# A change to a kernel

A Trainium2 kernel in Tile for eight cores. Each change is traced through the code before it is run; then its result is given, and at the end why.

## The inputs

From the reference program:

~~~python
kernel_name = 'mk_audio_tower_d1_tok_audfeat1024_r4_31e672'
~~~

The reference program's inputs, by name, type and shape, before any split over the cores:

~~~text
x: bfloat16 [32, 375, 80]
L0_tok_W1: bfloat16 [640, 256]
L0_tok_b1: bfloat16 [256]
L0_tok_W2: bfloat16 [256, 256]
L0_tok_b2: bfloat16 [256]
L0_tok_gamma: bfloat16 [256]
L0_tok_beta: bfloat16 [256]
L0_attn_kernel: bfloat16 [3, 16, 256, 64]
L0_attn_WO: bfloat16 [1, 1024, 256]
L0_ffn_shared_up: bfloat16 [1, 256, 1024]
L0_ffn_shared_down: bfloat16 [1, 1024, 256]
L0_ffn_routed_up: bfloat16 [8, 256, 1024]
L0_ffn_routed_down: bfloat16 [8, 1024, 256]
L0_ffn_router_w: bfloat16 [256, 8]
~~~

## The kernel

This version passes the check below.

~~~python
from contextlib import ExitStack
import concourse.bass as bass
import concourse.tile as tile
from concourse import mybir
from concourse.replica_groups import get_cc_xor_peer_info
BF = mybir.dt.bfloat16
F32 = mybir.dt.float32
ACT = mybir.ActivationFunctionType
ALU = mybir.AluOpType
AX = mybir.AxisListType
B, S, H, D = 4, 93, 16, 64
T = B * S
SB, NO = 96, 5
NB = 8 + NO
NS = 8 * SB + 64 * NO
NCH = (NS + 127) // 128
OFFS = [b * SB if b < 8 else 8 * SB + (b - 8) * 64 for b in range(NB + 1)]
PARTS = [(0, 192), (192, 320), (512, 256), (768, NS - 768)]
LINES = [(0, 512), (512, NS - 512)]
SG_AT = {8: (0,), 9: (1, 2), 10: (3, 4), 11: (5, 6), 12: (7, 8)}
SY_AT = {4: (0,), 5: (1,), 6: (2,), 7: (3,), 8: (4,), 9: (5,), 11: (6,)}
COMBINE_AT = {9: (0,), 10: (1, 2), 11: (3, 4), 12: (5, 6)}
GATED_AT = {5: (0,), 6: (1, 2), 7: (3, 4), 8: (5,)}
ST_DVE = (1, 3, 5, 7)
COPY_AT = {5: (3,)}
F16 = mybir.dt.float16
I32 = mybir.dt.int32
TT = 124
EPS = 1e-5
GROUPS = [list(range(8))]
def input_shard_spec():
    return {"x": (("core_a", "core_b", "hbm"), None, None)}
LIMIT = 40.0
def sync_dep(tc, inst, on, kind=mybir.DependencyClass.Sync):
    tc.add_manual_dep(inst.ins, on.ins.name, mybir.DependencyInfo(kind, mybir.DependencyReason.DATA), reason="order")
def kernel(tc, ins, outs):
    nc = tc.nc
    out = outs[0]
    with (
        tc.sbuf_pool(name="w", bufs=1) as wp,
        tc.sbuf_pool(name="s", bufs=1) as sp,
    ):
        es = ExitStack()
        ep = es.enter_context(tc.sbuf_pool(name="e", bufs=1))
        x = ins["x"]
        xs = ep.tile([94, B, 320], BF, name="xs", tag="t_d", bufs=1)
        nc.vector.memset(xs[64:94, :, 240:320], 0.0)
        nc.sync.dma_start(out=xs[0:93, :, :], in_=x[:, 0:372, :].rearrange("b (j f) d -> j b (f d)", f=4))
        CH = [(0, 107), (107, 107), (214, 106)]
        w1 = ep.tile([107, 3, 2, 256], BF, name="w1")
        W1 = ins["L0_tok_W1"].rearrange("(h r) n -> r h n", h=2)
        vec = ep.tile([4, 256], BF, name="vec")
        w2 = ep.tile([128, 2, 256], BF, name="w2")
        for c, (o, n) in enumerate(CH):
            (nc.sync if c == 1 else nc.scalar).dma_start(out=w1[0:n, c, :, :], in_=W1[o:o + n])
        nc.sync.dma_start(out=xs[93:94, :, 0:240], in_=x[:, 372:375, :].rearrange("b f d -> b (f d)").unsqueeze(0))
        for i, nm in enumerate(["L0_tok_b1", "L0_tok_b2", "L0_tok_gamma", "L0_tok_beta"]):
            (nc.scalar if i < 2 else nc.sync).dma_start(out=vec[i:i + 1, :], in_=ins[nm].rearrange("(a p) -> a p", a=1))
        nc.sync.dma_start(out=w2[:], in_=ins["L0_tok_W2"].rearrange("(k p) n -> p k n", p=128))
        nc.scalar.preload_act_table_set("natural_log_exp_and_others")
        wqk = ep.tile([128, 2, 2, 1024], BF, name="wqk")
        wqkv = ep.tile([128, 3, 16, 2, 64], BF, name="wqkv")
        wo = wp.tile([128, 8, 256], BF, name="wo")
        rw = wp.tile([128, 2, 8], BF, name="rw")
        up0 = wp.tile([128, 2, 1024], BF, name="up0")
        dn0 = wp.tile([128, 8, 256], BF, name="dn0")
        wr = wp.tile([128, 8, 4096], BF, name="wr")
        for i in range(3):
            nc.sync.dma_start(out=wqkv[:, i].rearrange("p h k d -> p h (k d)"),
                              in_=ins["L0_attn_kernel"][i].rearrange("h (p k) d -> p h (k d)", k=2))
        def late_loads(after):
            wov = ins["L0_attn_WO"][0].rearrange("(d p two) m -> two d p m", two=2, p=8)
            ds = [nc.sync.dma_start(out=wo[t * 64:(t + 1) * 64, :, :], in_=wov[t]) for t in range(2)]
            ds.append(nc.sync.dma_start(out=rw[:], in_=ins["L0_ffn_router_w"].rearrange("(k p) e -> p k e", p=128)))
            for e in range(9):
                us = ins["L0_ffn_shared_up"][0] if e == 0 else ins["L0_ffn_routed_up"][e - 1]
                dd = ins["L0_ffn_shared_down"][0] if e == 0 else ins["L0_ffn_routed_down"][e - 1]
                ds.append(nc.sync.dma_start(out=up0[:] if e == 0 else wr[:, e - 1, 0:2048].rearrange("p (k f) -> p k f", k=2),
                                            in_=us.rearrange("(k p) f -> p k f", p=128)))
                ds.append(nc.sync.dma_start(out=dn0[:] if e == 0 else wr[:, e - 1, 2048:4096].rearrange("p (k m) -> p k m", k=8),
                                            in_=dd.rearrange("(k p) m -> p k m", p=128)))
            for d in ds:
                sync_dep(tc, d, after)
        identf = wp.tile([128, 128], F32, name="identf")
        nc.gpsimd.memset(identf[:], 0.0)
        nc.gpsimd.affine_select(out=identf[:], in_=identf[:], compare_op=ALU.not_equal, fill=1.0, base=0,
                                pattern=[[-1, 128]], channel_multiplier=1)
        ident = wp.tile([128, 128], BF, name="ident")
        nc.vector.tensor_copy(ident[:], identf[:])
        ones = wp.tile([128, 128], BF, name="ones")
        nc.vector.memset(ones[:], 1.0)
        onesm = wp.tile([128, 128], BF, name="onesm")
        nc.vector.memset(onesm[:], 1.0 / 256)
        onesf = wp.tile([128, 1], F32, name="onesf")
        nc.vector.memset(onesf[:], 1.0)
        onesff = wp.tile([128, 128], F32, name="onesff")
        nc.vector.memset(onesff[:], 1.0)
        mhalf = wp.tile([128, 2], F32, name="mhalf")
        nc.vector.memset(mhalf[:], -0.5)
        epsc = wp.tile([128, 1], F32, name="epsc")
        nc.vector.memset(epsc[:], EPS)
        seli = wp.tile([32, 4], I32, name="seli")
        nc.gpsimd.iota(seli[:], [[-1, 4]], base=4, channel_multiplier=1)
        sel = wp.tile([32, 4], F32, name="sel")
        nc.vector.tensor_scalar(out=seli[:], in0=seli[:], scalar1=3, scalar2=None, op0=ALU.bitwise_and)
        nc.vector.tensor_scalar(out=sel[:], in0=seli[:], scalar1=0.0, scalar2=0.125, op0=ALU.is_equal, op1=ALU.mult)
        iotaS = wp.tile([128, NS], F16, name="iotaS")
        io8 = wp.tile([128, 8], F32, name="io8")
        io96 = wp.tile([128, 2, 8], F32, name="io96")
        io64 = wp.tile([128, 5], F32, name="io64")
        iob = wp.tile([1, NO], F32, name="iob")
        tri = wp.tile([128, 128], BF, name="tri")
        v = ep.tile([93, B, 16, 65], BF, name="v")
        def more_constants():
            nc.gpsimd.memset(v[:, :, :, 64:65], 1.0)
            nc.gpsimd.iota(iotaS[:], [[1, NS]], base=1, channel_multiplier=0, allow_small_or_imprecise_dtypes=True)
            nc.gpsimd.iota(io8[:], [[1, 8]], base=0, channel_multiplier=0, allow_small_or_imprecise_dtypes=True)
            for i in range(2):
                nc.gpsimd.iota(io96[:, i, :], [[SB, 8]], base=i, channel_multiplier=0, allow_small_or_imprecise_dtypes=True)
            nc.gpsimd.iota(io64[:], [[64, 5]], base=SB, channel_multiplier=0, allow_small_or_imprecise_dtypes=True)
            nc.gpsimd.iota(iob[:], [[1, NO]], base=0, channel_multiplier=0, allow_small_or_imprecise_dtypes=True)
            nc.gpsimd.memset(tri[:], 1.0)
            nc.gpsimd.affine_select(out=tri[:], in_=tri[:], compare_op=ALU.is_gt, fill=0.0, base=0,
                                    pattern=[[1, 128]], channel_multiplier=-1)
        more_constants()
        wsq = ep.tile([128, 2], F32, name="wsq")
        junk = ep.tile([128, 2048], BF, name="junk", tag="t_a", bufs=1)
        xT = ep.tile([107, 3, B, 94], BF, name="xT", tag="t_c", bufs=1)
        hhi = sp.tile([128, 2, T], BF, name="hhi")
        hlo = sp.tile([128, 2, T], BF, name="hlo")
        xn = sp.tile([128, 2, T], BF, name="xn")
        with tc.psum_pool(name="p1", bufs=1) as pp:
            pwm = pp.tile([128, 128], F32, name="pwm")
            def warm(n, after=None):
                for _ in range(n):
                    mm = nc.tensor.matmul(pwm[:], ones[:], ones[:], start=True, stop=True)
                    if after is not None:
                        sync_dep(tc, mm, after)
            warm(42)
            for c, (o, n) in enumerate(CH):
                pt = pp.tile([107, B, 94], BF, name="pt", bufs=2)
                for b in range(B):
                    nc.tensor.transpose(pt[0:n, b, :], xs[:, b, o:o + n], ident[0:94, 0:94])
                (nc.vector.tensor_copy if c != 1 else nc.scalar.copy)(xT[0:n, c, :, :], pt[0:n, :, :])
            pv = pp.tile([128, 4, 4], BF, name="pv", tag="sm")
            for m in range(2):
                nc.tensor.transpose(pv[:, m, :], vec[:, m * 128:(m + 1) * 128], ident[0:4, 0:4])
                nc.tensor.transpose(pv[:, 2 + m, :], vec[:, m:256:2], ident[0:4, 0:4])
            vecT = sp.tile([128, 4, 4], F32, name="vecT")
            nc.vector.tensor_copy(vecT[:], pv[:])
            h1f = ep.tile([128, 2, T], F32, name="h1f", tag="t_b", bufs=1)
            h1h = ep.tile([128, 2, T], BF, name="h1h", tag="t_e", bufs=1)
            h1l = ep.tile([128, 2, T], BF, name="h1l", tag="t_f", bufs=1)
            for m in range(2):
                ph = pp.tile([128, T], F32, name="ph", bufs=2)
                i = 0
                for c, (o, n) in enumerate(CH):
                    for hf in range(2):
                        nc.tensor.matmul(ph[:].rearrange("p (b s) -> p b s", b=B),
                                         w1[0:n, c, hf, m * 128:(m + 1) * 128],
                                         xT[0:n, c, :, hf:hf + 93], start=i == 0, stop=i == 5)
                        i += 1
                nc.scalar.activation(h1f[:, m, :], ph[:], ACT.Relu, bias=vecT[:, m, 0:1])
                nc.vector.tensor_copy(h1h[:, m, :], h1f[:, m, :])
                nc.vector.tensor_tensor(h1l[:, m, :], h1f[:, m, :], h1h[:, m, :], ALU.subtract)
            h2 = ep.tile([128, 2, T], F32, name="h2")
            st6 = ep.tile([128, 2, 6], F32, name="st6")
            mv = ep.tile([128, 2, 2], F32, name="mv")
            msm = ep.tile([128, 2], F32, name="msm")
            phs = [pp.tile([128, T], F32, name="ph", bufs=2) for m in range(2)]
            for m in range(2):
                ph = phs[m]
                i = 0
                for src in (h1h, h1l):
                    for k in range(2):
                        mm = nc.tensor.matmul(ph[:], w2[:, k, m:256:2], src[:, k, :], start=i == 0, stop=i == 3)
                        i += 1
                rl = nc.scalar.activation(h2[:, m, :], ph[:], ACT.Relu, bias=vecT[:, 2 + m, 1:2])
                nc.vector.bn_stats(st6[:, m, :], h2[:, m, :])
                nc.vector.bn_aggr(mv[:, m, :], st6[:, m, :])
            nc.vector.tensor_tensor(msm[:], mv[:, :, 0], mv[:, :, 0], ALU.mult)
            nc.vector.tensor_tensor(mv[:, :, 1], mv[:, :, 1], msm[:], ALU.add)
            ps4 = pp.tile([4, 128], F32, name="ps4", tag="sm")
            nc.tensor.transpose(ps4[:], mv[:].rearrange("p a b -> p (a b)"), identf[:])
            mine = ep.tile([4, 128], F32, name="mine")
            mi = nc.vector.tensor_copy(mine[:], ps4[:])
            every = ep.tile([32, 128], F32, name="every")
            with tc.collective(replica_groups=GROUPS, shared_outs=[every[:]], sems=1) as cc:
                (recv,) = cc.sems
                inc = cc.remote_dma_broadcast_einops(every[:], mine[:], remote_sem=recv, repeat="R p f -> S (R p) f")
                cc.wait_inc(recv, inc, acquire=[every[:]])
            for i in range(2):
                for k in range(2):
                    cpy = nc.vector.tensor_copy(wqk[:, i, k, :].rearrange("p (h d) -> p h d", d=64), wqkv[:, i, :, k, :])
                    sync_dep(tc, cpy, mi, mybir.DependencyClass.NoSync)
            for i in range(2):
                sq = nc.scalar.activation(junk[:], wqkv[:, i].rearrange("p h k d -> p (h k d)"), ACT.Square, accum_out=wsq[:, i:i + 1])
                sync_dep(tc, sq, rl, mybir.DependencyClass.NoSync)
            warm(14, after=mi)
            pg = pp.tile([128, 2, 2], F32, name="pg", tag="sm")
            nc.tensor.matmul(pg[:].rearrange("p a b -> p (a b)"), every[:], sel[:], start=True, stop=True)
            g = ep.tile([128, 2, 2], F32, name="g")
            gi = nc.vector.tensor_copy(g[:], pg[:])
            late_loads(gi)
            warm(38, after=gi)
            var = ep.tile([128, 2], F32, name="var")
            ab = ep.tile([128, 2, 2], F32, name="ab")
            nc.vector.tensor_tensor(var[:], g[:, :, 0], g[:, :, 0], ALU.mult)
            nc.vector.tensor_tensor(var[:], g[:, :, 1], var[:], ALU.subtract)
            nc.scalar.activation(var[:], var[:], ACT.Ln, bias=epsc[:])
            nc.scalar.activation(var[:], var[:], ACT.Exp, scale=-0.5)
            nc.vector.tensor_tensor(ab[:, 0, :], var[:], vecT[:, 2:4, 2], ALU.mult)
            nc.vector.tensor_tensor(ab[:, 1, :], g[:, :, 0], ab[:, 0, :], ALU.mult)
            nc.vector.tensor_tensor(ab[:, 1, :], vecT[:, 2:4, 3], ab[:, 1, :], ALU.subtract)
            hT = ep.tile([128, 2, T], F32, name="hT", tag="t_b", bufs=1)
            hsq = ep.tile([128, 2, T], BF, name="hsq", tag="t_c", bufs=1)
            for m in range(2):
                nc.vector.tensor_scalar(out=hhi[:, m, :], in0=h2[:, m, :], scalar1=ab[:, 0, m:m + 1], scalar2=ab[:, 1, m:m + 1],
                                        op0=ALU.mult, op1=ALU.add)
            nc.scalar.activation(hsq[:, 0, :], h2[:, 0, :], ACT.Square, scale=ab[:, 0, 0:1], bias=ab[:, 1, 0:1])
            nc.vector.tensor_tensor(hsq[:, 1, :], hhi[:, 1, :], hhi[:, 1, :], ALU.mult)
            for m in range(2):
                if m == 0:
                    nc.scalar.activation(hT[:, m, :], h2[:, m, :], ACT.Identity, scale=ab[:, 0, m:m + 1], bias=ab[:, 1, m:m + 1])
                else:
                    nc.vector.tensor_scalar(out=hT[:, m, :], in0=h2[:, m, :], scalar1=ab[:, 0, m:m + 1], scalar2=ab[:, 1, m:m + 1],
                                            op0=ALU.mult, op1=ALU.add)
                nc.gpsimd.tensor_tensor(hlo[:, m, :], hT[:, m, :], hhi[:, m, :], ALU.subtract)
            pm = pp.tile([128, T], F32, name="pm")
            pq = pp.tile([128, T], F32, name="pq")
            for k in range(2):
                nc.tensor.matmul(pm[:], onesm[:], hhi[:, k, :], start=k == 0, stop=k == 1)
            for k in range(2):
                hq = nc.tensor.matmul(pq[:], onesm[:], hsq[:, k, :], start=k == 0, stop=k == 1)
            warm(34, after=hq)
            msq = ep.tile([128, T], F32, name="msq", tag="t_d", bufs=1)
            rstd = ep.tile([128, T], F32, name="rstd", tag="t_e", bufs=1)
            rstdb = ep.tile([128, T], BF, name="rstdb")
            cen = ep.tile([128, 2, T], BF, name="cen", tag="t_f", bufs=1)
            HV = [slice(0, 186), slice(186, 372)]
            for hs in HV:
                nc.scalar.activation(msq[:, hs], pm[:, hs], ACT.Square)
                nc.vector.tensor_tensor(rstd[:, hs], pq[:, hs], msq[:, hs], ALU.subtract)
                nc.scalar.activation(rstd[:, hs], rstd[:, hs], ACT.Ln, bias=epsc[:])
                nc.scalar.activation(rstdb[:, hs], rstd[:, hs], ACT.Exp, scale=-0.5)
            for m in range(2):
                nc.vector.tensor_tensor(cen[:, m, :], hT[:, m, :], pm[:], ALU.subtract)
            for hs in HV:
                nc.vector.tensor_tensor(xn[:, :, hs], cen[:, :, hs], rstdb[:, hs].unsqueeze(1).broadcast_to([128, 2, 186]), ALU.mult)
        flag = sp.tile([1, 1], F32, name="flag")
        fl2 = sp.tile([1, 1], I32, name="fl2")
        acc = sp.tile([128, 3, 256], F32, name="acc")
        allo = [sp.tile([128, 7, 256], BF, name=f"allo{t}") for t in range(3)]
        ob = sp.tile([128, 3, 256], BF, name="ob")
        xfb = sp.tile([128, 3, 256], BF, name="xfb")
        gs = sp.tile([128, 8, T], BF, name="gs")
        xf = sp.tile([128, 3, 256], F32, name="xf")
        oh = sp.tile([124, 3, 2, 8], F32, name="oh")
        ohs = sp.tile([124, 3, 2, 8], F32, name="ohs")
        mk = sp.tile([124, 3, 8], BF, name="mk")
        base1 = sp.tile([124, 3, 8], F32, name="base1")
        s1 = sp.tile([124, 3, 8], F32, name="s1")
        sl0 = sp.tile([124, 3, 2], F32, name="sl0")
        G = sp.tile([124, 3, NS], BF, name="G")
        def one_hot(part, t, sl):
            o, n = PARTS[part]
            ga = sp.tile([124, 576], BF, name="ga", bufs=3)
            gb = sp.tile([124, 576], BF, name="gb", bufs=3)
            nc.vector.tensor_scalar(out=ga[:, 0:n], in0=iotaS[0:124, o:o + n], scalar1=sl[:, t, 0:1], scalar2=None, op0=ALU.is_equal)
            nc.vector.tensor_scalar(out=gb[:, 0:n], in0=iotaS[0:124, o:o + n], scalar1=sl[:, t, 1:2], scalar2=None, op0=ALU.is_equal)
            nc.vector.tensor_tensor(G[:, t, o:o + n], ga[:, 0:n], gb[:, 0:n], ALU.add)
        xTh = sp.tile([128, 2, T], BF, name="xTh")
        lg = sp.tile([124, 3, 8], F32, name="lg")
        m8 = sp.tile([124, 3, 8], F32, name="m8")
        ix = sp.tile([124, 3, 8], mybir.dt.uint32, name="ix")
        def attn_tiles():
            return (ep.tile([128, 2, 8, T], BF, name="qk"), ep.tile([93, B, 1024], BF, name="an"), ep.tile([128, 8, T], BF, name="attnT", tag="t_a", bufs=1),
                    ep.tile([128, 2, T], BF, name="xTl"))
        TG = dict(ph="udA", pl="d")
        qk, an, attnT, xTl = attn_tiles()
        with tc.psum_pool(name="p2", bufs=1) as pp:
            def attn_pv(b, q, pT):
                for hv in range(2):
                    po = pp.tile([93, 2, 2, 65], F32, name="po", tag="A", bufs=3)
                    for j in range(2):
                        for par in range(2):
                            jj = q * 4 + hv * 2 + j
                            nc.tensor.matmul(po[:, j, par, :], pT[:, par, hv * 2 + j, :], v[:, b, jj * 2 + par, :], start=True, stop=True)
                    rc = ep.tile([93, 4], F32, name="rc", bufs=2)
                    pf = po[:].rearrange("p a b c -> p (a b) c")
                    nc.vector.reciprocal(rc[:], pf[:, :, 64])
                    h0 = q * 8 + hv * 4
                    nc.vector.tensor_tensor(an[:, b, h0 * 64:h0 * 64 + 256].rearrange("p (h d) -> p h d", d=64), pf[:, :, 0:64],
                                            rc[:].unsqueeze(2).broadcast_to([93, 4, 64]), ALU.mult)
            def attn_tr(b, p0=0, n=8):
                pt = pp.tile([128, 8, 94], BF, name="pt", tag="x", bufs=1)
                for p in range(p0, p0 + n):
                    nc.tensor.transpose(pt[:, p, 0:93], an[:, b, p * 128:(p + 1) * 128], ident[0:93, 0:93])
                nc.scalar.copy(attnT[:, p0:p0 + n, b * S:(b + 1) * S], pt[:, p0:p0 + n, 0:93])
            m2s, r2s, phs2, pxs = {}, {}, {}, {}
            def ln2_mm(t, lo=0, hi=12):
                ts = slice(t * TT, (t + 1) * TT)
                if lo == 0:
                    phs2[t] = pp.tile([124, 256], F32, name="ph", tag=TG["ph"][t], bufs=3 if TG["ph"][t] == "A" else 2)
                ph = phs2[t]
                for n in range(lo, hi):
                    if n < 4:
                        nc.tensor.matmul(ph[:, n % 2:256:2], (hhi if n < 2 else hlo)[:, n % 2, ts], ident[:], start=n == 0, stop=False)
                    else:
                        nc.tensor.matmul(ph[:], attnT[:, n - 4, ts], wo[:, n - 4, :], start=False, stop=n == 11)
            def ln2_stats(t):
                s6 = ep.tile([124, 6], F32, name="s6", bufs=2)
                m2 = m2s[t] = ep.tile([124, 2], F32, name="m2", bufs=3)
                r2 = r2s[t] = ep.tile([124, 1], F32, name="r2", bufs=3)
                nc.vector.bn_stats(s6[:], phs2[t][:])
                nc.vector.bn_aggr(m2[:], s6[:])
                nc.vector.tensor_scalar(out=r2[:], in0=m2[:, 1:2], scalar1=EPS, scalar2=None, op0=ALU.add)
                nc.gpsimd.tensor_tensor(r2[:], r2[:], mhalf[0:124, 0:1], ALU.pow)
            def ln2_xf(t):
                nc.vector.tensor_scalar(out=xf[0:124, t, :], in0=phs2[t][:], scalar1=m2s[t][:, 0:1], scalar2=r2s[t][:],
                                        op0=ALU.subtract, op1=ALU.mult)
                nc.scalar.copy(acc[0:124, t, :], phs2[t][:])
            def ln2_acc(t):
                nc.gpsimd.tensor_tensor(acc[0:124, t, :], acc[0:124, t, :], xf[0:124, t, :], ALU.add)
            def ln2_tr(t):
                ts = slice(t * TT, (t + 1) * TT)
                px = pp.tile([128, 2, TT], F32, name="px", tag="x", bufs=1)
                for k in range(2):
                    nc.tensor.transpose(px[:, k, :], xf[0:124, t, k * 128:(k + 1) * 128], identf[0:124, 0:124])
                nc.scalar.copy(xTh[:, :, ts], px[:])
                pxs[t] = px
            def ln2_xl(t):
                ts = slice(t * TT, (t + 1) * TT)
                nc.vector.tensor_tensor(xTl[:, :, ts], pxs[t][:], xTh[:, :, ts], ALU.subtract)
            def ln2_xb(t):
                nc.gpsimd.tensor_copy(xfb[0:124, t, :], xf[0:124, t, :])
            def ln2_lg(t):
                ts = slice(t * TT, (t + 1) * TT)
                pl = pp.tile([124, 8], F32, name="pl", tag=TG["pl"], bufs=3 if TG["pl"] == "A" else 2)
                i = 0
                for src in (xTh, xTl):
                    for k in range(2):
                        nc.tensor.matmul(pl[:], src[:, k, ts], rw[:, k, :], start=i == 0, stop=i == 3)
                        i += 1
                nc.vector.max(m8[:, t, :], pl[:])
                nc.vector.max_index(ix[:, t, :], m8[:, t, :], pl[:])
                return pl
            def keep_lg(t, pl):
                nc.scalar.copy(lg[:, t, :], pl[:])
            def project_qk():
                for j in range(8):
                    for i in range(2):
                        pq = pp.tile([128, T], F32, name="pq", tag="A", bufs=3)
                        for k in range(2):
                            nc.tensor.matmul(pq[:], wqk[:, i, k, j * 128:(j + 1) * 128], xn[:, k, :], start=k == 0, stop=k == 1)
                        (nc.vector.tensor_copy if i else nc.scalar.copy)(qk[:, i, j, :], pq[:])
            for t in range(3):
                nc.gpsimd.memset(allo[t][:], 0.0)
            project_qk()
            def v_half(b, j):
                pq = pp.tile([93, 512], F32, name="pvv", tag="A", bufs=3)
                for k in range(2):
                    nc.tensor.matmul(pq[:], xn[:, k, b * S:(b + 1) * S], wqkv[:, 2, 8 * j:8 * j + 8, k, :], start=k == 0, stop=k == 1)
                (nc.vector.tensor_copy if j else nc.scalar.copy)(v[:, b, 8 * j:8 * j + 8, 0:64], pq[:].rearrange("p (h d) -> p h d", d=64))
            lastexp = [None]
            scl = ep.tile([128, 1], F32, name="scl")
            def scores(b, q):
                bs = slice(b * S, (b + 1) * S)
                pss = [pp.tile([93, 512], F32, name=f"ps{par}", tag="ud"[par], bufs=2) for par in range(2)]
                for j in range(4):
                    for par in range(2):
                        rs = slice(par * 64, par * 64 + 64)
                        nc.tensor.matmul(pss[par][:, j * 93:j * 93 + 93], qk[rs, 1, q * 4 + j, bs], qk[rs, 0, q * 4 + j, bs],
                                         start=True, stop=True)
                pT = ep.tile([93, 2, 4, 93], BF, name="pT", bufs=3)
                for par in range(2):
                    lastexp[0] = nc.scalar.activation(pT[:, par].rearrange("p b c -> p (b c)"), pss[par][:, 0:372], ACT.Exp, scale=scl[0:93, :])
                return pT
            pw = pp.tile([128, 2], F32, name="pw", tag="x", bufs=1)
            nc.tensor.matmul(pw[:], onesff[:], wsq[:], start=True, stop=True)
            nrm = ep.tile([128, 2], F32, name="nrm")
            nc.vector.tensor_copy(nrm[:], pw[:])
            nc.vector.tensor_tensor(nrm[:, 0:1], nrm[:, 0:1], nrm[:, 1:2], ALU.mult)
            nc.vector.tensor_scalar(out=scl[:], in0=nrm[:, 0:1], scalar1=(LIMIT * 256 / 1.05) ** 2, scalar2=1.0 / 65536,
                                    op0=ALU.is_le, op1=ALU.mult)
            nc.vector.tensor_scalar(out=flag[:], in0=nrm[0:1, 0:1], scalar1=(LIMIT * 256 / 1.05) ** 2, scalar2=None, op0=ALU.is_gt)
            pTs = {}
            v_half(0, 0)
            for i in range(8):
                b, q = i // 2, i % 2
                pTs[i] = scores(b, q)
                if i < 7:
                    v_half((i + 1) // 2, (i + 1) % 2)
                if i in (3, 5, 7):
                    attn_tr(b - 1)
                if 1 <= i < 7:
                    attn_pv((i - 1) // 2, (i - 1) % 2, pTs.pop(i - 1))
            pre = nc.scalar.preload_act_table_set("gelu_and_others")
            sync_dep(tc, pre, lastexp[0], mybir.DependencyClass.NoSync)
            with tc.manual_schedule(engines={mybir.EngineType.PE, mybir.EngineType.Activation, mybir.EngineType.DVE, mybir.EngineType.Pool}):
                def fill(n):
                    pf = pp.tile([93, 2, 512], F32, name="ps", bufs=2)
                    for _ in range(n):
                        nc.tensor.matmul(pf[:, 0, :], ones[:, 0:93], wqk[:, 0, 0, 0:512], start=True, stop=True)
                def shared_up(t):
                    ts = slice(t * TT, (t + 1) * TT)
                    for h in (0, 4):
                        pu = pp.tile([128, 4, TT], F32, name="su", tag="u", bufs=2)
                        for f in range(4):
                            for k in range(2):
                                nc.tensor.matmul(pu[:, f, :], up0[:, k, (h + f) * 128:(h + f + 1) * 128], xTh[:, k, ts],
                                                 start=k == 0, stop=k == 1)
                        nc.scalar.activation(gs[:, h:h + 4, ts], pu[:], ACT.Gelu)
                def choices(t0, n):
                    ts = slice(t0, t0 + n)
                    nc.vector.tensor_tensor(oh[:, ts], io8[0:124, :].unsqueeze(1).unsqueeze(1).broadcast_to([124, n, 2, 8]),
                                            ix[:, ts, 0:2].unsqueeze(3).broadcast_to([124, n, 2, 8]), ALU.is_equal)
                    nc.vector.tensor_tensor(mk[:, ts], oh[:, ts, 0, :], oh[:, ts, 1, :], ALU.add)
                def static_slots(pq, t0, n):
                    ts = slice(t0, t0 + n)
                    nc.vector.tensor_tensor(base1[:, ts], pq[:], io96[0:124, 1:2, :].broadcast_to([124, n, 8]), ALU.add)
                    nc.vector.scalar_tensor_tensor(out=s1[:, ts], in0=pq[:], scalar=float(SB), in1=base1[:, ts], op0=ALU.is_lt, op1=ALU.mult)
                    nc.vector.tensor_tensor(ohs[:, ts], oh[:, ts], s1[:, ts].unsqueeze(2).broadcast_to([124, n, 2, 8]), ALU.mult)
                    nc.vector.tensor_reduce(sl0[:, ts], ohs[:, ts], AX.X, ALU.add)
                def fill(n):
                    pf = pp.tile([93, 512], F32, name="pf", tag="u", bufs=2)
                    for _ in range(n):
                        nc.tensor.matmul(pf[:], ones[:, 0:93], up0[:, 0, 0:512], start=True, stop=True)
                pls, pa = {}, {}
                def shared_down(t, lo=0, hi=8):
                    if lo == 0:
                        pa[t] = pp.tile([124, 256], F32, name=f"pa{t}", tag="A", bufs=3)
                    for f in range(lo, hi):
                        nc.tensor.matmul(pa[t][:], gs[:, f, t * TT:(t + 1) * TT], dn0[:, f, :], start=f == 0, stop=False)
                ln2_mm(0, 0, 8)
                attn_pv(3, 0, pTs.pop(6))
                ln2_mm(0, 8, 12)
                attn_pv(3, 1, pTs.pop(7))
                attn_tr(3, 0, 4)
                ln2_stats(0)
                ln2_mm(1)
                attn_tr(3, 4, 4)
                ln2_stats(1)
                ln2_xf(0)
                ln2_mm(2)
                ln2_tr(0)
                ln2_xf(1)
                ln2_stats(2)
                ln2_xl(0)
                fill(1)
                ln2_xf(2)
                pls[0] = ln2_lg(0)
                keep_lg(0, pls[0])
                ln2_tr(1)
                ln2_xl(1)
                shared_up(0)
                pls[1] = ln2_lg(1)
                choices(0, 2)
                keep_lg(1, pls[1])
                ln2_tr(2)
                for t in range(3):
                    ln2_xb(t)
                pq01 = pp.tile([124, 2, 8], F32, name="pq01", tag="d", bufs=2)
                nc.tensor.matmul(pq01[:], tri[0:124, 0:124], mk[:, 0:2, :], start=True, stop=False)
                nc.tensor.matmul(pq01[:, 1, :], ones[0:124, 0:124], mk[:, 0, :], start=False, stop=True)
                ln2_xl(2)
                shared_up(1)
                static_slots(pq01, 0, 2)
                pls[2] = ln2_lg(2)
                one_hot(0, 0, sl0)
                choices(2, 1)
                keep_lg(2, pls[2])
                shared_down(0, 0, 5)
                pq2 = pp.tile([124, 1, 8], F32, name="pq2", tag="d", bufs=2)
                for i, (a, t) in enumerate(((ones, 0), (ones, 1), (tri, 2))):
                    nc.tensor.matmul(pq2[:, 0, :], a[0:124, 0:124], mk[:, t, :], start=i == 0, stop=i == 2)
                one_hot(0, 1, sl0)
                static_slots(pq2, 2, 1)
                one_hot(0, 2, sl0)
                shared_up(2)
                shared_down(0, 5, 8)
                for t in range(3):
                    ln2_acc(t)
                pc = pp.tile([128, 8], F32, name="pc", tag="x", bufs=1)
                for t in range(3):
                    nc.tensor.matmul(pc[:], ones[0:124, :], mk[:, t, :], start=t == 0, stop=t == 2)
            es.close()
            ep = es.enter_context(tc.sbuf_pool(name="f", bufs=1))
            nc.gpsimd.memset(ob[96:128, :, :], 0.0)
            es2 = ExitStack()
            ET = mybir.EngineType
            es2.enter_context(tc.manual_schedule(engines={ET.PE, ET.Activation, ET.DVE, ET.Pool}))
            cmp = ep.tile([128, 8, 5], F32, name="cmp")
            nb = ep.tile([128, 8], F32, name="nb")
            ni = ep.tile([128, 8], F32, name="ni")
            en = ep.tile([128, 8], F32, name="en")
            st = ep.tile([128, 8], F32, name="st")
            sb = ep.tile([124, 3, 8], F32, name="sb")
            sl = ep.tile([124, 3, 2], F32, name="sl")
            def overflow_blocks():
                nc.vector.tensor_tensor(cmp[:], pc[:].unsqueeze(2).broadcast_to([128, 8, 5]),
                                        io64[:].unsqueeze(1).broadcast_to([128, 8, 5]), ALU.is_gt)
                nc.vector.tensor_reduce(nb[:], cmp[:], AX.X, ALU.add)
                nc.vector.tensor_tensor_scan(en[:], onesf[:].broadcast_to([128, 8]), nb[:], 0.0, ALU.mult, ALU.add)
                nc.vector.scalar_tensor_tensor(out=ni[:], in0=nb[:], scalar=64.0, in1=io96[:, 0, :], op0=ALU.mult, op1=ALU.add)
                nc.vector.tensor_scalar(out=st[:], in0=en[:], scalar1=64.0, scalar2=float(7 * SB), op0=ALU.mult, op1=ALU.add)
                nc.vector.tensor_tensor(st[:], st[:], ni[:], ALU.subtract)
            def all_slots():
                nc.vector.tensor_tensor(sb[:], base1[:], st[0:124, :].unsqueeze(1).broadcast_to([124, 3, 8]), ALU.add)
                nc.vector.scalar_tensor_tensor(out=sb[:], in0=s1[:], scalar=0.0, in1=sb[:], op0=ALU.is_equal, op1=ALU.mult)
                nc.vector.tensor_tensor(sb[:], sb[:], s1[:], ALU.add)
                nc.vector.tensor_tensor(ohs[:], oh[:], sb[:].unsqueeze(2).broadcast_to([124, 3, 2, 8]), ALU.mult)
                nc.vector.tensor_reduce(sl[:], ohs[:], AX.X, ALU.add)
            xg = ep.tile([128, 2, NS], BF, name="xg")
            def gather(oc, w):
                for m in range(2):
                    pg = pp.tile([128, 512], F32, name="pg", tag="d", bufs=2)
                    for t in range(3):
                        nc.tensor.matmul(pg[:, 0:w], xfb[0:124, t, m * 128:(m + 1) * 128], G[:, t, oc:oc + w], start=t == 0, stop=t == 2)
                    (nc.vector.tensor_copy if m else nc.scalar.copy)(xg[:, m, oc:oc + w], pg[:, 0:w])
            gather(*PARTS[0])
            shared_down(1, 0, 4)
            overflow_blocks()
            for t in range(3):
                one_hot(1, t, sl0)
            ce = ep.tile([1, NO, 8], F32, name="ce")
            be = ep.tile([1, NO], F32, name="be")
            bi = ep.tile([1, NO], I32, name="bi")
            nc.vector.tensor_tensor(ce[:], iob[:].unsqueeze(2).broadcast_to([1, NO, 8]),
                                    en[0:1, :].unsqueeze(1).broadcast_to([1, NO, 8]), ALU.is_ge)
            nc.vector.tensor_reduce(be[:], ce[:], AX.X, ALU.add)
            nc.vector.tensor_scalar(out=bi[:], in0=be[:], scalar1=7.0, scalar2=None, op0=ALU.min)
            nc.vector.scalar_tensor_tensor(out=fl2[:], in0=en[0:1, 7:8], scalar=float(NO), in1=flag[:], op0=ALU.is_gt, op1=ALU.max)
            ex = ep.tile([124, 3, 8], F32, name="ex")
            dn_ = ep.tile([124, 3, 8], F32, name="dn_")
            sm = ep.tile([124, 3], F32, name="sm")
            gt = ep.tile([124, 3, 2], F32, name="gt")
            ab2 = ep.tile([124, 3, 2], F32, name="ab2")
            def gates_0():
                nc.vector.tensor_tensor(ex[:], m8[:], m8[:, :, 0:1].broadcast_to([124, 3, 8]), ALU.subtract)
                nc.scalar.activation(ex[:], ex[:], ACT.Tanh, scale=0.5)
            def gates_a():
                nc.vector.tensor_scalar(out=dn_[:], in0=ex[:], scalar1=-1.0, scalar2=1.0, op0=ALU.mult, op1=ALU.add)
                nc.vector.reciprocal(dn_[:], dn_[:])
                nc.vector.scalar_tensor_tensor(out=ex[:], in0=ex[:], scalar=1.0, in1=dn_[:], op0=ALU.add, op1=ALU.mult)
            def gates_b():
                nc.vector.tensor_reduce(sm[:], ex[:], AX.X, ALU.add)
                nc.vector.reciprocal(sm[:], sm[:])
                nc.vector.tensor_tensor(gt[:], ex[:, :, 0:2], sm[:].unsqueeze(2).broadcast_to([124, 3, 2]), ALU.mult)
            def gates_c():
                dl = ep.tile([124, 3, 2], F32, name="dl")
                nc.vector.tensor_tensor(dl[:, :, 0], sl[:, :, 1], sl[:, :, 0], ALU.subtract)
                nc.vector.tensor_tensor(dl[:, :, 1], gt[:, :, 1], gt[:, :, 0], ALU.subtract)
                nc.vector.reciprocal(dl[:, :, 0], dl[:, :, 0])
                nc.vector.tensor_tensor(ab2[:, :, 0], dl[:, :, 0], dl[:, :, 1], ALU.mult)
                nc.vector.tensor_tensor(ab2[:, :, 1], ab2[:, :, 0], sl[:, :, 0], ALU.mult)
                nc.vector.tensor_tensor(ab2[:, :, 1], gt[:, :, 0], ab2[:, :, 1], ALU.subtract)
            Gg = ep.tile([124, 3, NS], BF, name="Gg")
            lis = {}
            def gate_line(i):
                o, n = LINES[i // 3]
                t = i % 3
                lis[i] = ep.tile([124, 576], BF, name="li", bufs=6)
                nc.gpsimd.tensor_scalar(out=lis[i][:, 0:n], in0=iotaS[0:124, o:o + n], scalar1=ab2[:, t, 0:1], scalar2=ab2[:, t, 1:2],
                                        op0=ALU.mult, op1=ALU.add)
            def gated(i):
                o, n = LINES[i // 3]
                nc.vector.tensor_tensor(Gg[:, i % 3, o:o + n], lis[i][:, 0:n], G[:, i % 3, o:o + n], ALU.mult)
            wbs = {}
            def copy_weights(o):
                wc = wbs[o] = ep.tile([128, 4096], BF, name="wc", bufs=NO)
                _, (ev,) = nc.values_load_multi_w_load_instructions(
                    bi[0:1, o:o + 1], engines=[ET.Pool], min_val=0, max_val=7,
                    skip_runtime_bounds_check_because="the value was clamped to 7 and counts from 0")
                nc.gpsimd.tensor_copy(wc[:], wr[:, ev, :])
            def copy_half(o, h):
                if h == 0:
                    wbs[o] = ep.tile([128, 4096], BF, name="wc", bufs=NO)
                _, (ev,) = nc.values_load_multi_w_load_instructions(
                    bi[0:1, o:o + 1], engines=[ET.DVE], min_val=0, max_val=7,
                    skip_runtime_bounds_check_because="the value was clamped to 7 and counts from 0")
                hs = slice(h * 2048, h * 2048 + 2048)
                nc.vector.tensor_copy(wbs[o][:, hs], wr[:, ev, hs])
            g1s = {}
            def weights(b):
                return wr[:, b, :] if b < 8 else wbs[b - 8][:]
            yT = ep.tile([128, 2, NS], BF, name="yT")
            def block_up(b):
                wb = weights(b)
                o, n = OFFS[b], OFFS[b + 1] - OFFS[b]
                g1s[b] = ep.tile([128, 8, SB], BF, name="g1", bufs=3)
                w = 4 if n > 64 else 8
                for h in range(0, 8, w):
                    pu = pp.tile([128, 512], F32, name="pub", tag="u", bufs=2)
                    for f in range(w):
                        for k in range(2):
                            nc.tensor.matmul(pu[:, f * n:f * n + n], wb[:, k * 1024 + (h + f) * 128:k * 1024 + (h + f + 1) * 128],
                                             xg[:, k, o:o + n], start=k == 0, stop=k == 1)
                    nc.scalar.activation(g1s[b][:, h:h + w, 0:n], pu[:, 0:w * n].rearrange("p (f n) -> p f n", n=n), ACT.Gelu)
            def block_down(b):
                wb = weights(b)
                o, n = OFFS[b], OFFS[b + 1] - OFFS[b]
                pd = pp.tile([128, 2, SB], F32, name="pd", tag="d", bufs=2)
                for m in range(2):
                    for f in range(8):
                        nc.tensor.matmul(pd[:, m, 0:n], wb[:, 2048 + f * 256 + m * 128:2048 + f * 256 + (m + 1) * 128], g1s[b][:, f, 0:n],
                                         start=f == 0, stop=f == 7)
                nc.vector.tensor_copy(yT[:, :, o:o + n], pd[:, :, 0:n])
            STs = {}
            def scatter_g(i):
                n = min(128, NS - i * 128)
                pt = pp.tile([128, 3, 128], BF, name="pt", tag="x", bufs=1)
                for t in range(3):
                    nc.tensor.transpose(pt[0:n, t, 0:TT], Gg[:, t, i * 128:i * 128 + n], ident[0:124, 0:124])
                STs[i] = ep.tile([128, 3, TT], BF, name="ST", bufs=NCH)
                (nc.vector.tensor_copy if i in ST_DVE else nc.scalar.copy)(STs[i][0:n], pt[0:n, :, 0:TT])
            def scatter_y(i):
                py = pp.tile([128, 2, 128], BF, name="py", tag="d", bufs=2)
                for m in range(2):
                    nc.tensor.transpose(py[:, m, :], yT[:, m, i * 128:i * 128 + 128], ident[:])
                ys[i] = ep.tile([128, 256], BF, name="y", bufs=NCH)
                nc.vector.tensor_copy(ys[i][:], py[:].rearrange("p a b -> p (a b)"))
            def last_down():
                wb = weights(NB - 1)
                pd = pp.tile([64, 256], F32, name="pdl", tag="d", bufs=2)
                for f in range(8):
                    nc.tensor.matmul(pd[:], g1s[NB - 1][:, f, 0:64], wb[:, 2048 + f * 256:2048 + (f + 1) * 256], start=f == 0, stop=f == 7)
                ys[NCH - 1] = ep.tile([128, 256], BF, name="y", bufs=NCH)
                nc.vector.tensor_copy(ys[NCH - 1][0:64], pd[:])
            def combine(i):
                n = min(128, NS - i * 128)
                for t in range(3):
                    nc.tensor.matmul(pa[t][:], STs[i][0:n, t, :], ys[i][0:n], start=False, stop=i == NCH - 1)
            for o in range(3):
                copy_weights(o)
            ys = {}
            for b in range(NB + 1):
                if b < NB:
                    block_up(b)
                if b == 0:
                    shared_down(1, 4, 8)
                    shared_down(2)
                if b in (1, 3, 7):
                    gather(*PARTS[(b + 3) // 3])
                if b < 3:
                    one_hot(2, b, sl0)
                if b == 2:
                    all_slots()
                if 3 <= b < 6:
                    one_hot(3, b - 3, sl)
                for i in SG_AT.get(b, ())[0:1]:
                    scatter_g(i)
                for i in COMBINE_AT.get(b, ()):
                    combine(i)
                if b == NB:
                    scatter_y(7)
                    last_down()
                elif b >= 1:
                    block_down(b - 1)
                if 1 <= b < 5:
                    (gates_0, gates_a, gates_b, gates_c)[b - 1]()
                if b == 4:
                    for i in range(6):
                        gate_line(i)
                for i in SG_AT.get(b, ())[1:]:
                    scatter_g(i)
                for i in SY_AT.get(b, ()):
                    scatter_y(i)
                for i in GATED_AT.get(b, ()):
                    gated(i)
                if b in (9, 10):
                    copy_half(4, b - 9)
                for o in COPY_AT.get(b, ()):
                    copy_weights(o)
            for i in (NCH - 2, NCH - 1):
                combine(i)
            for t in range(3):
                nc.vector.tensor_tensor(ob[0:124, t, :], pa[t][:], acc[0:124, t, :], ALU.add)
            es2.close()
        es.close()
        fl = nc.values_load(fl2[0:1, 0:1], min_val=0, max_val=1, skip_runtime_bounds_check_because="the comparison writes 0 or 1")
        with tc.If(fl > 0):
            ep = es.enter_context(tc.sbuf_pool(name="z", bufs=1))
            TG.update(ph="AAA", pl="A")
            with tc.psum_pool(name="pz", bufs=1) as pp:
                wqk = ep.tile([128, 2, 2, 1024], BF, name="wqk")
                wqkv = ep.tile([128, 3, 16, 2, 64], BF, name="wqkv")
                v = ep.tile([93, B, 16, 65], BF, name="v")
                nc.vector.memset(v[:, :, :, 64:65], 1.0)
                qk, an, attnT, xTl = attn_tiles()
                for i in range(3):
                    nc.sync.dma_start(out=wqkv[:, i].rearrange("p h k d -> p h (k d)"),
                                      in_=ins["L0_attn_kernel"][i].rearrange("h (p k) d -> p h (k d)", k=2))
                for i in range(2):
                    for k in range(2):
                        nc.vector.tensor_copy(wqk[:, i, k, :].rearrange("p (h d) -> p h d", d=64), wqkv[:, i, :, k, :])
                project_qk()
                for b in range(B):
                    bs = slice(b * S, (b + 1) * S)
                    for q in range(2):
                        v_half(b, q)
                    for q in range(2):
                        ps = pp.tile([93, 2, 512], F32, name="ps", bufs=2)
                        mx = ep.tile([93, 2, 4], F32, name="mx")
                        pe = ep.tile([93, 2, 4, 93], BF, name="pe")
                        for j in range(4):
                            for par in range(2):
                                rs = slice(par * 64, par * 64 + 64)
                                nc.tensor.matmul(ps[:, par, j * 93:j * 93 + 93], qk[rs, 0, q * 4 + j, bs], qk[rs, 1, q * 4 + j, bs],
                                                 start=True, stop=True)
                        nc.vector.tensor_reduce(mx[:], ps[:, :, 0:372].rearrange("p a (b c) -> p a b c", c=93), AX.X, ALU.max)
                        nc.vector.tensor_scalar(out=mx[:], in0=mx[:], scalar1=-1.0 / 65536, scalar2=None, op0=ALU.mult)
                        for par in range(2):
                            for j in range(4):
                                nc.scalar.activation(pe[:, par, j, :], ps[:, par, j * 93:j * 93 + 93], ACT.Exp, scale=1.0 / 65536,
                                                     bias=mx[:, par, j:j + 1])
                        pt = pp.tile([93, 8, 94], BF, name="fpt", tag="x", bufs=1)
                        pT = ep.tile([93, 2, 4, 93], BF, name="pT", bufs=2)
                        for par in range(2):
                            for j in range(4):
                                nc.tensor.transpose(pt[:, par * 4 + j, 0:93], pe[:, par, j, :], ident[0:93, 0:93])
                        for par in range(2):
                            nc.vector.tensor_copy(pT[:, par, :, :], pt[:, par * 4:par * 4 + 4, 0:93])
                        attn_pv(b, q, pT)
                    attn_tr(b)
                for t in range(3):
                    ln2_mm(t)
                    ln2_stats(t)
                    ln2_xf(t)
                    ln2_tr(t)
                    ln2_xl(t)
                    ln2_xb(t)
                    keep_lg(t, ln2_lg(t))
                    ln2_acc(t)
                ixf = ep.tile([124, 3, 2], F32, name="ixf")
                nc.vector.tensor_copy(ixf[:], ix[:, :, 0:2])
                oh = ep.tile([124, 3, 2, 8], F32, name="oh")
                nc.vector.tensor_tensor(oh[:], io8[0:124, :].unsqueeze(1).unsqueeze(1).broadcast_to([124, 3, 2, 8]),
                                        ixf[:].unsqueeze(3).broadcast_to([124, 3, 2, 8]), ALU.is_equal)
                gd = ep.tile([124, 3, 8], F32, name="gd")
                ex = ep.tile([124, 3, 8], F32, name="ex")
                sm = ep.tile([124, 3], F32, name="sm")
                nc.vector.tensor_tensor(gd[:], oh[:, :, 0, :], oh[:, :, 1, :], ALU.add)
                nc.vector.tensor_tensor(ex[:], lg[:], m8[:, :, 0:1].broadcast_to([124, 3, 8]), ALU.subtract)
                nc.scalar.activation(ex[:], ex[:], ACT.Exp)
                nc.vector.tensor_reduce(sm[:], ex[:], AX.X, ALU.add)
                nc.vector.reciprocal(sm[:], sm[:])
                nc.vector.tensor_tensor(gd[:], gd[:], ex[:], ALU.mult)
                nc.vector.tensor_tensor(gd[:], gd[:], sm[:].unsqueeze(2).broadcast_to([124, 3, 8]), ALU.mult)
                for e in range(9):
                    wu = up0[:].rearrange("p k f -> p (k f)") if e == 0 else wr[:, e - 1, 0:2048]
                    wd = dn0[:].rearrange("p f m -> p (f m)") if e == 0 else wr[:, e - 1, 2048:4096]
                    g1 = ep.tile([128, 8, T], BF, name="g1", bufs=2)
                    for f in range(8):
                        pu = pp.tile([128, 2, 512], F32, name="ps", bufs=2)
                        for k in range(2):
                            nc.tensor.matmul(pu[:, 0, 0:T], wu[:, k * 1024 + f * 128:k * 1024 + (f + 1) * 128], xTh[:, k, :],
                                             start=k == 0, stop=k == 1)
                        nc.scalar.activation(g1[:, f, :], pu[:, 0, 0:T], ACT.Gelu)
                    for t in range(3):
                        pd = pp.tile([124, 256], F32, name="pd", tag="A", bufs=3)
                        for f in range(8):
                            nc.tensor.matmul(pd[:], g1[:, f, t * TT:(t + 1) * TT], wd[:, f * 256:(f + 1) * 256], start=f == 0, stop=f == 7)
                        if e == 0:
                            nc.vector.tensor_tensor(acc[0:124, t, :], pd[:], acc[0:124, t, :], ALU.add)
                        else:
                            nc.vector.scalar_tensor_tensor(out=(ob if e == 8 else acc)[0:124, t, :], in0=pd[:], scalar=gd[:, t, e - 1:e],
                                                           in1=acc[0:124, t, :], op0=ALU.mult, op1=ALU.add)
            es.close()
        with tc.collective(replica_groups=GROUPS, shared_outs=[a[:] for a in allo], sems=3) as cc:
            for arm in tc.SwitchCoreId([mybir.EngineType.Pool], n=128):
                rank = arm.logical % 8
                base = arm.logical - rank
                if rank:
                    peer = get_cc_xor_peer_info(arm.logical, rank)
                    for t in range(3):
                        cc.remote_dma(allo[t][:, rank - 1, :], ob[:, t, :], remote_sem=cc.sems[t], pid=peer.peer_pid,
                                      routing_id=peer.peer_routing_id, dma_engine_mask=peer.peer_dma_mask)
                else:
                    cc.wait_entry_barrier(synchronizes=[a[:] for a in allo])
                    n = sum(get_cc_xor_peer_info(base + r, r).peer_dma_mask.bit_count() for r in range(1, 8))
                    for t in range(3):
                        cc.wait_inc(cc.sems[t], n, acquire=[allo[t][:]])
        ov = out.rearrange("b s d -> (b s) d").rearrange("(r i p) d -> p r i d", p=124, i=3)
        nc.scalar.dma_start(out=ov[:, 0], in_=ob[0:124, :, :])
        for t in range(3):
            (nc.scalar if t == 1 else nc.sync).dma_start(out=ov[:, 1:8, t], in_=allo[t][0:124, :, :])
~~~

## The check

Each version is built for the chip and then run in the instruction-level simulator with its race detector on. The run must end, and the outputs must be finite and agree with the reference within bounds. A version can fail by a data race, a semaphore race, a deadlock, NaN or inf, wrong values, a read of memory that it has not written, or a refusal by the build. The simulator fills memory that was never written with NaN and refuses most reads of bytes that still belong to an earlier tile. Tile gives a tile its slot at its first write; tiles of one tag take their slots in the order in which the code first writes them, while other ready work may be reordered; a deadlock over slots is found when the kernel is built.

## Change 1, to the kernel above

~~~diff
--- before.py
+++ after.py
@@ -15,14 +15,14 @@
 NS = 8 * SB + 64 * NO
 NCH = (NS + 127) // 128
 OFFS = [b * SB if b < 8 else 8 * SB + (b - 8) * 64 for b in range(NB + 1)]
-PARTS = [(0, 192), (192, 320), (512, 256), (768, NS - 768)]
+PARTS = [(0, SB), (SB, 512 - SB), (512, 256), (768, NS - 768)]
 LINES = [(0, 512), (512, NS - 512)]
 SG_AT = {8: (0,), 9: (1, 2), 10: (3, 4), 11: (5, 6), 12: (7, 8)}
 SY_AT = {4: (0,), 5: (1,), 6: (2,), 7: (3,), 8: (4,), 9: (5,), 11: (6,)}
 COMBINE_AT = {9: (0,), 10: (1, 2), 11: (3, 4), 12: (5, 6)}
 GATED_AT = {5: (0,), 6: (1, 2), 7: (3, 4), 8: (5,)}
 ST_DVE = (1, 3, 5, 7)
-COPY_AT = {5: (3,)}
+COPY_AT = {5: (2, 3)}
 F16 = mybir.dt.float16
 I32 = mybir.dt.int32
 TT = 124
@@ -451,34 +451,31 @@
                 ln2_xf(2)
                 pls[0] = ln2_lg(0)
                 keep_lg(0, pls[0])
+                fill(2)
                 ln2_tr(1)
                 ln2_xl(1)
                 shared_up(0)
                 pls[1] = ln2_lg(1)
-                choices(0, 2)
                 keep_lg(1, pls[1])
                 ln2_tr(2)
                 for t in range(3):
                     ln2_xb(t)
-                pq01 = pp.tile([124, 2, 8], F32, name="pq01", tag="d", bufs=2)
-                nc.tensor.matmul(pq01[:], tri[0:124, 0:124], mk[:, 0:2, :], start=True, stop=False)
-                nc.tensor.matmul(pq01[:, 1, :], ones[0:124, 0:124], mk[:, 0, :], start=False, stop=True)
+                fill(2)
                 ln2_xl(2)
+                pls[2] = ln2_lg(2)
+                choices(0, 3)
                 shared_up(1)
-                static_slots(pq01, 0, 2)
-                pls[2] = ln2_lg(2)
-                one_hot(0, 0, sl0)
-                choices(2, 1)
                 keep_lg(2, pls[2])
-                shared_down(0, 0, 5)
-                pq2 = pp.tile([124, 1, 8], F32, name="pq2", tag="d", bufs=2)
-                for i, (a, t) in enumerate(((ones, 0), (ones, 1), (tri, 2))):
-                    nc.tensor.matmul(pq2[:, 0, :], a[0:124, 0:124], mk[:, t, :], start=i == 0, stop=i == 2)
-                one_hot(0, 1, sl0)
-                static_slots(pq2, 2, 1)
-                one_hot(0, 2, sl0)
+                pq = pp.tile([124, 3, 8], F32, name="pq", tag="d", bufs=2)
+                nc.tensor.matmul(pq[:], tri[0:124, 0:124], mk[:], start=True, stop=False)
+                nc.tensor.matmul(pq[:, 1, :], ones[0:124, 0:124], mk[:, 0, :], start=False, stop=False)
+                for t in range(2):
+                    nc.tensor.matmul(pq[:, 2, :], ones[0:124, 0:124], mk[:, t, :], start=False, stop=t == 1)
+                static_slots(pq, 0, 3)
+                for t in range(3):
+                    one_hot(0, t, sl0)
                 shared_up(2)
-                shared_down(0, 5, 8)
+                shared_down(0)
                 for t in range(3):
                     ln2_acc(t)
                 pc = pp.tile([128, 8], F32, name="pc", tag="x", bufs=1)
@@ -520,9 +517,9 @@
                     (nc.vector.tensor_copy if m else nc.scalar.copy)(xg[:, m, oc:oc + w], pg[:, 0:w])
             gather(*PARTS[0])
             shared_down(1, 0, 4)
-            overflow_blocks()
             for t in range(3):
                 one_hot(1, t, sl0)
+            overflow_blocks()
             ce = ep.tile([1, NO, 8], F32, name="ce")
             be = ep.tile([1, NO], F32, name="be")
             bi = ep.tile([1, NO], I32, name="bi")
@@ -631,7 +628,7 @@
                 n = min(128, NS - i * 128)
                 for t in range(3):
                     nc.tensor.matmul(pa[t][:], STs[i][0:n, t, :], ys[i][0:n], start=False, stop=i == NCH - 1)
-            for o in range(3):
+            for o in range(2):
                 copy_weights(o)
             ys = {}
             for b in range(NB + 1):
~~~

### Trace

1. Hunks in order.
 - `PARTS`: the first two column ranges become (0, 96) and (96, 416). They are used by `one_hot(0/1, ...)` on `G`, `ga`, `gb`, and by `gather` on `xg` through PSUM tag "d".
 - `COPY_AT` and `range(2)`: the Pool copy of overflow weights for o=2 moves to b=5; tag `wc`.
 - `fill(2)` is added twice: PSUM tag "u".
 - Routing: `choices(0, 3)`, one `pq` [124,3,8] on tag "d" in place of `pq01` and `pq2`, one `static_slots(pq, 0, 3)`; `pls[2]` comes before `shared_up(1)`; `shared_down(0)` is whole.
 - `overflow_blocks()` moves after the three `one_hot(1, t, sl0)`.

2. Widths. NS = 8*96 + 64*5 = 1088. The parts are 0..96, 96..512, 512..768 and 768..1088, which cover everything without overlap. `ga` and `gb` are 576 wide and the largest n is 416. In `gather`, w = 416 fits `pg` [128, 512] F32, exactly one 2 KiB bank, and a matmul of 416 columns is under 512. Sizes are sound.

3. Do the consumers of `xg` still find their columns written? `xg` is a fresh tile of pool "f". Its only writer is `gather`: `(nc.vector.tensor_copy if m else nc.scalar.copy)(xg[:, m, oc:oc + w], pg[:, 0:w])`. Its only reader is `block_up`: `xg[:, k, o:o + n]` with `OFFS[b] = b * SB` for b < 8.
 - Before the loop: `gather(*PARTS[0])` now writes columns 0..96. Formerly it wrote 0..192.
 - b=0: `block_up(0)` reads 0..96, which is written. `if b in (1, 3, 7)` is false.
 - b=1: the body begins `if b < NB: block_up(b)`. `block_up(1)` has o = 96, n = 96, and reads 96..192 for k = 0 and 1. The gather of `PARTS[(1 + 3) // 3]` = `PARTS[1]` = (96, 416) stands later in the same trip, at `if b in (1, 3, 7)`. So 96..192 has no writer yet.
 - b=2: reads 192..288, covered by the gather in b=1.
 - b=3: reads 288..384. Its gather is index 6 // 3 = 2, columns 512..768, first read in part by block 5 (480..576) at b=5. At b=7 index 10 // 3 = 3 gives 768 and up, first read by block 8. Those are in order.
 Only block 1 is out of order.

4. Could a scheduler put the gather before those matmuls? The region is under `tc.manual_schedule` for PE, Activation, DVE and Pool, so PE is among the engines held to the written order. Independently, dependencies come from the access history in code order: the read of 96..192 is traced before the write, making that write a write-after-read that waits for the read. The gather's copies cannot come first. Could the old loop line have been edited? The last hunk touches only `for o in range(3)`, with `for b in range(NB + 1)` as context; `if b in (1, 3, 7)` is unchanged.

5. What do those bytes hold? `xg` got its slot at the first write, by `gather(*PARTS[0])`, so the build has a slot to point to. Columns 96..192 in both k rows are either never written, hence NaN, or hold leftovers of pool "e" tiles from before `es.close()`. Either way this version has not written them for this tile. The first matmul of `block_up(1)` with k = 0 consumes them as moving operand on every core, whatever the routing drew.

6. Does something earlier stop the build or run? PSUM tag "d": `ph` of t=1 is finished by `ln2_xf(1)`, then `pls[0]`, `pls[1]`, `pls[2]`, `pq` rotate over two slots. `pls[2]` needs `pls[0]` free, whose last reader `keep_lg(0, ...)` is earlier. `pq` needs `pls[1]` free, and `keep_lg(1, ...)` precedes it on Activation. The following `pg` needs `pls[2]` free: `keep_lg(2, ...)` is already written, after the Gelu of `shared_up(1)`, which needs PE work earlier than `pq`. No cycle.

7. Tag "u": the first `fill(2)` follows `fill(1)`; `ph` of t=0 is released by `ln2_xf(0)`. The second `fill(2)` takes the slot of the first `su` tile of `shared_up(0)`, whose Gelu precedes `keep_lg(1, ...)` on Activation and depends only on finished PE work. The fill operands `ones[:, 0:93]` and `up0` [128, 512] are a legal 512-column product into one bank; `up0` is DMA-loaded by `late_loads`. Nothing waits in a circle.

8. The accumulation in `pq`: the first matmul has start=True over all 24 columns, so the bank's bits are cleared and then set on those columns. The Trainium skill's PSUM page says later matmuls without the first flag add where the bit is set, so row 1 gains the mk[:,0] sum and row 2 the mk[:,0] and mk[:,1] sums. Same sums as the two old tiles. `mk` is written for all three by `choices(0, 3)`, after `pls[2]` set `ix[:, 2, :]`. `xTl` for t=2 comes from `ln2_xl(2)` just before.

9. `static_slots(pq, 0, 3)`: shapes [124,3,8] agree with `base1`, `s1`, and the broadcast of `io96[0:124, 1:2, :]`; only `pq[:]` is in PSUM for each instruction. `sl0` is whole before the three `one_hot(0, t, sl0)`.

10. `overflow_blocks()` still precedes `ce`, which reads `en`. `pc` on tag "x" is read before `scatter_g` takes that single slot at b=8. The delay is harmless.

11. `COPY_AT` at b=5: `wbs[2]` and `wbs[3]` exist before `block_up(10)` and `block_up(11)`; five `wc` slots serve five tiles. `bi` was written earlier. `shared_down(0)` runs f = 0..7 with start at f == 0, and `gs` for t=0 is complete. No fault.

12. Weighing. The certain fault is `block_up(1)` reading `xg` columns 96..192 ahead of `gather(*PARTS[1])`, on every schedule. The routing changes hold up, and no slot cycle precedes it at build. The forecast is an unwritten read in the expert loop, reported at the PE matmul. The nearest alternative label is NaN, should the read itself be let through and the product flow into `pub` and Gelu.

Verdict before the run: it reads memory that it has not written, or goes out of bounds (chance of passing: 3 in 100).

### Result

The version read memory that it had not written, or went out of bounds.

~~~text
concourse.bass_interp.WorkerFailure: Worker process crashed during simulation: 1 (exit code 1), 2 (exit code 1), 3 (exit code 1), 4 (exit code 1), 5 (exit code 1), 6 (exit code 1), 7 (exit code 1), 8 (exit code 1)
Worker 1 raised RuntimeError: Attempt to read data for sbuf tensor xg_1105 (id: 132) accessed memory that's potentially conflicting with
- msq_443 (line 236, id: 55)
(The other workers' errors are in this exception's `raised`, and on stderr.)
~~~

## Trying a fix

Steps 3 and 5 found it: `block_up(1)` reads `xg` columns 96 to 192 before `gather(*PARTS[1])` writes them. Worker 1's `xg_1105` is that tile, and `msq_443` the closed pool's tile whose bytes remain there. The gather has to stand in trip 0.

~~~diff
--- before.py
+++ after.py
@@ -638,5 +638,5 @@
                     shared_down(1, 4, 8)
                     shared_down(2)
-                if b in (1, 3, 7):
+                if b in (0, 3, 7):
                     gather(*PARTS[(b + 3) // 3])
                 if b < 3:
~~~

With b = 0 the index (0 + 3) // 3 is still 1, so columns 96 to 512 are written before `block_up(1)`; trips 3 and 7 are unchanged. The needed `G` columns come from `one_hot(1, t, sl0)` before the loop. The two `pg` tiles reuse tag "d" slots whose copies stand earlier on both engines, so no slot cycle appears. The remaining risk is a fault in the reordered routing that the first one hid. Chance of passing: 90 in 100.

The patched version passed the check.

The run confirms that gathering `PARTS[1]` in trip 0 cures the fault; the patched version was not run on a chip. Only the condition's first number changed, so the routing, `fill` and `COPY_AT` edits stay. What it gives up is the old place of that gather, behind `block_up(1)`, whose matmuls now follow it. By the code, the call could also stand just before the loop, after the three `one_hot(1, t, sl0)` (not run).

## Why change 1 failed

The deciding rule comes from the check's statement: the simulator refuses most reads of bytes that still belong to an earlier tile, made before the new tile has written them. Before the change, the first gather wrote columns 0 to 192, which covered block 1 although the loop line was the same. On a chip the result would be wrong too: by the code, expert block 1 would compute on stale bytes (not run).

The trace in hindsight. The forecast was right, and steps 3 and 4 decided it: the first found the read ahead of its write, the second shut out a reordering.

Step 5 left open whether the bytes were unwritten or "leftovers of pool "e" tiles"; the message settles on leftovers. Step 12's place, "at the PE matmul", stays likely, since the message names no instruction. Its alternative, NaN flowing into `pub`, did not come first. No second fault was named, and the patched version passes with the routing, `fill` and `COPY_AT` edits that steps 6 to 11 weighed.

To carry over. When a change shrinks the column range of an early producer step, walk the consumer loop with the new bounds and check that each trip's read is written by an earlier statement, including statement order inside the trip.
